# A change to a kernel

A Trainium2 kernel in raw Bass. Each change is traced through the code before it is run; then its result is given, and at the end why.

## The inputs

From the reference program:

~~~python
kernel_name = 'mk_gnn_resnorm_d1_gnn_r64_a9a081'
_drawn_inputs = setup_inputs
def setup_inputs(seed: int=0):
    np.random.seed(seed)
    _w = jnp.asarray
    def _rec_inputs():
        import jax
        import jax.numpy as jnp
        _gk = jax.random.key(seed)
        x = -0.000202 + 1 * jax.random.normal(jax.random.fold_in(_gk, 1), (100000, 64), jnp.float32)
        src = jax.random.randint(jax.random.fold_in(_gk, 2), (50000,), 0, 100000, jnp.int32)
        dst = jax.random.randint(jax.random.fold_in(_gk, 3), (50000,), 0, 100000, jnp.int32)
        _o = jnp.argsort(dst, stable=True)
        src = src[_o]
        dst = dst[_o]
        edge_attr_32 = -8.62073e-06 + 0.999901 * jax.random.normal(jax.random.fold_in(_gk, 12), (50000, 32), jnp.float32)
        return (x, src, dst, edge_attr_32)
    x, src, dst, edge_attr_32 = _rec_inputs()
    def _L0_gnn_setup():
        import jax, jax.numpy as jnp
        import numpy as np
        IN_DIM, E_DIM, OUT_DIM = (64, 32, 64)
        N_NODES, N_EDGES = (100000, 15625)
        NEG_SLOPE = 0.2
        key = jax.random.key(seed)
        ks = jax.random.split(key, 9)
        gain = float(np.sqrt(2.0))
        def xavier(k, shape):
            fan_out, fan_in = shape
            std = gain * np.sqrt(2.0 / (fan_in + fan_out))
            return jax.random.normal(k, shape, dtype=jnp.float32) * std
        nfeats = jax.random.normal(ks[0], (N_NODES, IN_DIM), dtype=jnp.float32)
        efeats = jax.random.normal(ks[1], (N_EDGES, E_DIM), dtype=jnp.float32)
        src = jax.random.randint(ks[2], (N_EDGES,), 0, N_NODES, dtype=jnp.int32)
        dst = jax.random.randint(ks[3], (N_EDGES,), 0, N_NODES, dtype=jnp.int32)
        proj_w = xavier(ks[4], (OUT_DIM, IN_DIM + E_DIM))
        attn_w = xavier(ks[5], (1, 2 * IN_DIM))
        attn_b = jnp.zeros((1,), dtype=jnp.float32)
        apply_w = xavier(ks[6], (OUT_DIM, IN_DIM + OUT_DIM))
        apply_b = jnp.zeros((OUT_DIM,), dtype=jnp.float32)
        return {'nfeats': nfeats, 'efeats': efeats, 'src': src, 'dst': dst, 'proj_w': proj_w, 'attn_w': attn_w, 'attn_b': attn_b, 'apply_w': apply_w, 'apply_b': apply_b}
    _L0_gnn_all = _L0_gnn_setup()
    _L0_gnn_in = {k: v for k, v in _L0_gnn_all.items() if k in ('proj_w', 'attn_w', 'attn_b', 'apply_w', 'apply_b')}
    del _L0_gnn_all
    return {'x': x, 'src': src, 'dst': dst, 'edge_attr_32': edge_attr_32, 'L0_gnn_proj_w': _L0_gnn_in['proj_w'], 'L0_gnn_attn_w': _L0_gnn_in['attn_w'], 'L0_gnn_attn_b': _L0_gnn_in['attn_b'], 'L0_gnn_apply_w': _L0_gnn_in['apply_w'], 'L0_gnn_apply_b': _L0_gnn_in['apply_b']}
def setup_inputs(seed=0):
    import zlib
    import numpy as np
    out = dict(_drawn_inputs(seed))
    spreads = {'L0_gnn_apply_b': (0.0, 0.1)}
    factors = {}
    for name, (base, spread) in spreads.items():
        noise = np.random.default_rng([zlib.crc32(name.encode()), seed]).standard_normal(out[name].shape)
        drawn = base * np.exp(spread * noise) if base else spread * noise
        out[name] = jnp.asarray(drawn.astype(out[name].dtype))
    for name, factor in factors.items():
        out[name] = (out[name] * factor).astype(out[name].dtype)
    return out
~~~

## The kernel

This version passes the check below. Parts that the changes do not touch are left out, as marked.

~~~python
import concourse.bass as bass
from concourse import mybir
from contextlib import ExitStack
FP32, BF16, I32 = mybir.dt.float32, mybir.dt.bfloat16, mybir.dt.int32
ALU, ACT, AX = mybir.AluOpType, mybir.ActivationFunctionType, mybir.AxisListType
# ... lines 6 to 12 stand in the diff
LAST_NODES = N_NODES - (NW - 1) * NPB
RING = 12
NSB = -(-NQ // 4)
WC = -(-NSB * 16 // 80) * 16
# ... lines 17 to 22 stand in the diff
def gnn_kernel(nc, x, src, dst, ef, proj_w, attn_w, attn_b, apply_w, apply_b, out):
    ef_scratch = nc.dram_tensor("ef_scratch", (NWP, P * FE), FP32, kind="Internal").ap()
# ... lines 25 to 30 stand in the diff
            return ctx.enter_context(nc.sbuf_tensor(name, shape, dt))
        def sem(name):
            return ctx.enter_context(nc.semaphore(name))
        bank = [ctx.enter_context(nc.psum_tensor(f"bank{i}", [P, 512], FP32)) for i in range(8)]
        iota_i = sb("iota_i", [P, NWP], I32)
        ident = sb("ident", [P, P])
        order_i = sb("order_i", [P, PW], I32)
        order = sb("order", [P, PW])
        node_i = sb("node_i", [P, 2], I32)
        node_id = sb("node_id", [P, 2])
        base_i = sb("base_i", [P, 5], I32)
        base = sb("base", [P, 5])
# ... lines 43 to 48 stand in the diff
        eps_col = sb("eps_col", [P, 1])
        proj_sb = sb("proj_sb", [F, FV])
        a1_twice = sb("a1_twice", [F, 2 * F])
        a2_sb = sb("a2_sb", [F, F])
        a2_t = sb("a2_t", [F, F])
        edge_w = sb("edge_w", [FV, P])
        node_w = sb("node_w", [P, 2 * F])
        attn_dst = sb("attn_dst", [P, PW])
        attn_b_col = sb("attn_b_col", [P, 1])
# ... lines 58 to 63 left out
        bias3 = sb("bias3", [3, 8 * F], BF16)
# ... lines 65 to 67 left out
        parity = sb("parity", [P, NWP, 2])
        src_col = sb("src_col", [P, NWP], I32)
        links = sb("links", [16, NSB, 3, P + 1], BF16)
        same = links[:, :, 0, :]
        apart = links[:, :, 1, :]
# ... lines 73 to 78 stand in the diff
        last_node = sb("last_node", [P, 1])
        block_key = sb("block_key", [P, 1])
        chunk_begin = sb("chunk_begin", [P, 1])
        chunk_edge = sb("chunk_edge", [P, 1])
# ... lines 83 to 123 left out
        def sb_early(name, shape, dt=FP32):
            return early.enter_context(nc.sbuf_tensor(name, shape, dt))
# ... lines 126 to 137 left out
        win_src_i = sb_early("win_src_i", [WC, 5, P], I32)
        win_src = sb_early("win_src", [WC, 5, P])
        win_dst = win_src
        local = sb_early("local", [WC, 5, P])
        local16 = sb_early("local16", [WC, 5, P], BF16)
# ... lines 143 to 151 stand in the diff
        span_i = sb("span_i", [P, NW], I32)
        rest = sb("rest", [P, NW])
        n_chunks = sb("n_chunks", [P, NW])
        ones_row = sb("ones_row", [P, NW])
        chunks_to = sb("chunks_to", [P, NW])
# ... lines 157 to 181 left out
        scale = sb("scale", [PW, 2])
# ... lines 183 to 197 left out
        vt_ps = bank[0][0:FV, :].rearrange("p (w e) -> p w e", w=4)
        xt_ps = bank[1][:, 0:4 * PW].rearrange("p (w n) -> p w n", w=4)
        y_ps = bank[2][:, 0:4 * (F + 1)].rearrange("p (w f) -> p w f", w=4)
# ... lines 201 to 206 stand in the diff
        s_iota = sem("s_iota")
        s_weights = [sem(f"s_weights{i}") for i in range(11)]
        s_ds = sem("s_ds")
# ... lines 210 to 233 left out
        s_gath = [sem(f"s_gath{i}") for i in range(RING)]
        s_ef = [sem(f"s_ef{i}") for i in range(RING)]
        s_x = [sem(f"s_x{i}") for i in range(RING)]
        s_loc = [sem(f"s_loc{i}") for i in range(4)]
        s_tr = sem("s_tr")
        s_cp = sem("s_cp")
        s_ys = sem("s_ys")
        s_ycp = sem("s_ycp")
        s_hot_t = sem("s_hot_t")
        s_parts = sem("s_parts")
# ... lines 244 to 256 left out
        s_stat = sem("s_stat")
        s_var = sem("s_var")
        s_ln = sem("s_ln")
# ... lines 260 to 265 stand in the diff
        s_fix = sem("s_fix")
        s_where = sem("s_where")
        s_c_src = sem("s_c_src")
# ... lines 269 to 301 left out
        def all_stored(eng):
            for slot in range(3):
                n = len(range(slot, NQ, 3))
                extra = NW - 4 * (NQ - 1) - 1 if (NQ - 1) % 3 == slot else 0
                eng.wait_ge(s_store[slot], 16 * (n + extra + 1))
# ... lines 307 to 323 left out
        def _(sp):
            for slot in range(3):
                sp.sem_inc(s_store[slot], 16)
            sp.sem_inc(s_norm, 4)
            sp.dma_start(dst_rows_i[:], dst.rearrange("(q e) -> q e", e=RE)).then_inc(s_weights[0], 16)
            sp.wait_ge(s_pad, 1)
            sp.dma_start(prev_i[1:RQ, :], dst[0:(RQ - 1) * RE].rearrange("(q e) -> q e", e=RE)[:, RE - 1:RE],
                         allow_slow_non_contiguous=True).then_inc(s_weights[1], 16)
# ... lines 332 to 335 left out
            sp.dma_start(edge_w[0:F, F:F + 1], attn_w[:, 0:F].rearrange("o f -> f o"),
                         allow_slow_non_contiguous=True).then_inc(s_weights[7], 16)
            sp.dma_start(attn_dst[0:F, 0:1], attn_w[:, F:2 * F].rearrange("o f -> f o"),
                         allow_slow_non_contiguous=True).then_inc(s_weights[8], 16)
            sp.dma_start(attn_dst[F:P, 1:2], attn_w[:, F:2 * F].rearrange("o f -> f o"),
                         allow_slow_non_contiguous=True).then_inc(s_weights[8], 16)
            sp.dma_start(attn_b_col[:], attn_b.unsqueeze(0).to_broadcast([P, 1])).then_inc(s_weights[9], 16)
            sp.dma_start(bias_f[:], apply_b.unsqueeze(0).to_broadcast([3, F])).then_inc(s_weights[10], 16)
            sp.wait_ge(s_starts, 1)
            sp.dma_start(first_scratch.rearrange("(c p) -> p c", c=5), first_edge[:],
                         allow_slow_non_contiguous=True).then_inc(s_first_out, 16)
            def edge_features(c):
                sp.wait_ge(s_wef, 16 * (c + 1))
                sp.dma_start(ef_scratch[c * WC:(c + 1) * WC, :], win_ef[:]).then_inc(s_wef_out, 16)
# ... lines 350 to 360 left out
            sp.dma_start(first_row[:], first_scratch.unsqueeze(0).to_broadcast([P, NWP])).then_inc(s_first_row, 16)
            def load(q, j):
# ... lines 363 to 366 left out
                if isinstance(q, int) and q == NQ - 1:
                    for w in range(NW - 4 * (NQ - 1)):
                        g = 4 * q + w
                        n_here = min(NPB, N_NODES - g * NPB)
                        sp.dma_start(x_sb[0:n_here // 2, j, w, :],
                                     x[g * NPB:g * NPB + n_here, :].rearrange("(p j) f -> p (j f)", j=2)
                                     ).then_inc(s_x[j], 16)
                else:
                    sp.dma_start(x_sb[:, j, :, :],
                                 x[bass.ds(q * (4 * NPB), 4 * NPB), :].rearrange("(w p j) f -> p w (j f)", w=4, j=2)
                                 ).then_inc(s_x[j], 16)
# ... lines 378 to 381 left out
                sp.dma_start(pair_b[:, j % 4, :],
                             pair_scratch[bass.ds(q * 4, 4), :].rearrange("w e -> (w e)").unsqueeze(0)
                             .to_broadcast([PW, 4 * P])).then_inc(s_loc[j % 4], 16)
            def step(q, j, i):
                if isinstance(q, int) and q in (4, 6, 8, 10):
# ... lines 387 to 392 stand in the diff
                    slot = (j - 13) % 3
                    sp.wait_ge(s_norm, m + 5)
                    if isinstance(m, int) and m == NQ - 1:
                        for w in range(NW - 4 * (NQ - 1)):
                            g = 4 * m + w
                            n_here = min(NPB, N_NODES - g * NPB)
                            sp.dma_start(out[g * NPB:g * NPB + n_here, :].rearrange("(p j) f -> p (j f)", j=2),
                                         out_sb[0:n_here // 2, slot, 2 * w:2 * w + 2, :]
                                         .rearrange("p c f -> p (c f)")).then_inc(s_store[slot], 16)
                    else:
                        sp.dma_start(out[bass.ds(m * (4 * NPB), 4 * NPB), :]
                                     .rearrange("(w p j) f -> p w (j f)", w=4, j=2),
                                     out_sb[:, slot, :, :].rearrange("p (w j) f -> p w (j f)", w=4)
                                     ).then_inc(s_store[slot], 16)
            load(0, 0)
            quads(sp, step, NQ - 1 + 13)
            all_stored(sp)
        @block.gpsimd
        def _(pool):
            nc.gpsimd.iota(iota_i[:, 0:P], pattern=[[1, P]], base=0, channel_multiplier=-1).then_inc(s_iota, 1)
# ... lines 413 to 418 stand in the diff
            pool.wait_ge(s_starts, 1)
            def edge_features(c):
                ge(pool, s_wef_out, 16 * c)
                pool.indirect_dma_start(out=win_ef[:], out_offset=None,
                                        in_=ef.rearrange("a b -> (a b)").unsqueeze(0),
                                        in_offset=bass.IndirectOffsetOnAxis(ap=start_ef[:, c:c + 1], axis=1)
                                        ).then_inc(s_wef, 16)
            edge_features(0)
            for c in range(5):
                pool.indirect_dma_start(out=win_src_i[:, c, :], out_offset=None, in_=src.unsqueeze(0),
                                        in_offset=bass.IndirectOffsetOnAxis(ap=start_i[:, c:c + 1], axis=1)
                                        ).then_inc(s_wsrc, 16)
            for c in range(5):
                pool.indirect_dma_start(out=win_dst_i[:, c, :], out_offset=None, in_=dst.unsqueeze(0),
                                        in_offset=bass.IndirectOffsetOnAxis(ap=start_i[:, c:c + 1], axis=1)
                                        ).then_inc(s_wdst, 16)
            def step(q, j, i):
# ... lines 436 to 441 left out
                ge(pool, s_tr, q - RING + 1)
                part(pool)
                for w in range(4):
                    pool.indirect_dma_start(out=v_sb[:, j, w, 0:F], out_offset=None, in_=x,
                                            in_offset=bass.IndirectOffsetOnAxis(
# ... lines 447 to 452 stand in the diff
                edge = pool.value_load(chunk_i[0:1, 0:1], min_val=0, max_val=N_EDGES - P)
                node = pool.value_load(chunk_i[0:1, 1:2], min_val=0, max_val=N_NODES - NPB)
                pool.dma_start(c_src[:], src[bass.ds(edge, P)].unsqueeze(1),
                               allow_slow_non_contiguous=True).then_inc(s_c_src, 16)
                pool.dma_start(c_x[:], x[bass.ds(node, NPB), :].rearrange("(p j) f -> p (j f)", j=2)
                               ).then_inc(s_c_x, 16)
                pool.dma_start(c_v[:, F:FV], ef[bass.ds(edge, P), :]).then_inc(s_c_ef, 16)
                pool.wait_ge(s_c_src, g * 16 + 16)
                part(pool)
                pool.indirect_dma_start(out=c_v[:, 0:F], out_offset=None, in_=x,
                                        in_offset=bass.IndirectOffsetOnAxis(ap=c_src[:, 0:1], axis=0)
# ... lines 464 to 475 left out
        def _(act):
            nc.scalar.preload_act_table_set("natural_log_exp_and_others")
            def step(q, j, i):
                a, m = q - 1, q - 13
                if is_quad(a):
                    act.wait_ge(s_ys, a + 1)
                    nc.scalar.copy(y_sb[:, (j - 1) % RING, :, :], y_ps).then_inc(s_ycp, 1)
                if is_quad(q):
# ... lines 484 to 487 left out
                    nc.scalar.copy(xt_sb[:, j, :, :], xt_ps).then_inc(s_cp, 1)
                    if j % 6 == 5 and not (isinstance(q, int) and q + 7 >= NQ):
                        act.wait_ge(s_setup, 1)
                        nc.scalar.copy(src_now[:, j // 6, :], src_col[:, bass.ds((q + 7) * 4, 24)]).then_inc(s_src, 1)
                if is_pair_step(q, j):
                    t, at = i * 6 + (j - 12) // 2, (j - 12) % 4
                    act.wait_ge(s_var, t * 3 + 3)
                    nc.scalar.activation(ln_var[:, at:at + 2, :], var64[:, at:at + 2, :], ACT.Ln,
                                         bias=eps_col[0:PW, :], scale=1.0 / F).then_inc(s_ln, 1)
                if is_pair_step(q, j):
                    act.wait_ge(s_ln, t * 2 + 1)
                    nc.scalar.activation(rstd[:, at:at + 2, :], ln_var[:, at:at + 2, :], ACT.Exp,
                                         scale=-0.5).then_inc(s_ln, 1)
                if is_quad(m):
                    act.wait_ge(s_shift, i * 6 + (j - 13) // 2 + 1)
                    slot, n = slot_round(j, i, 13, 3)
                    act.wait_ge(s_store[slot], 16 * n)
                    for b in range(8):
                        last = nc.scalar.activation(out_sb[:, slot, b, :], r_sb[:, (j - 13) % 4, b, :], ACT.Identity,
                                                    bias=shift[:, (j - 13) % 4, b:b + 1],
                                                    scale=rstd[:, (j - 13) % 4, b:b + 1])
                    last.then_inc(s_norm, 1)
                if is_batch_step(q, j, 3):
                    k = i * 3 + (j - 6) // 4
# ... lines 512 to 517 stand in the diff
                nc.scalar.activation(scale[:], drop[:], ACT.Exp)
                for half in range(2):
                    last = nc.scalar.activation(c_exp[:, half, :], c_logit[:, half, :], ACT.Exp,
                                                bias=minus_max[:, half:half + 1])
                last.then_inc(s_c_exp, 1)
# ... lines 523 to 526 left out
                nc.scalar.activation(c_rstd[:], c_ln[:], ACT.Exp, scale=-0.5).then_inc(s_c_rstd, 1)
            repair(act, fix)
        @block.tensor
        def _(pe):
# ... lines 531 to 535 left out
            nc.tensor.transpose(bank[0][:, 64:128], a1_twice[:], ident[0:F, 0:F]).then_inc(s_wt, 1)
            pe.wait_ge(s_a2t, 1)
            pe.wait_ge(s_weights[3], 16)
            nc.tensor.matmul(bank[1][0:FV, 0:F], proj_sb[:], a2_t[:], start=True, stop=True).then_inc(s_ew, 1)
# ... lines 540 to 549 left out
            nc.tensor.transpose(bank[3][:, 0:WC], win_src[:, 4, :], ident[0:WC, 0:WC]).then_inc(s_src_t, 1)
# ... lines 551 to 553 left out
            nc.tensor.transpose(bank[2][:, 0:WC], local[:, 4, :], ident[0:WC, 0:WC]).then_inc(s_loc_t, 1)
            pe.wait_ge(s_setup, 1)
            def step(q, j, i):
                a, b, c = q - 1, q - 2, q - 9
                if is_quad(a):
                    pe.wait_ge(s_cp, a + 1)
# ... lines 560 to 565 left out
                    for w in range(4):
                        at = 256 * ((j - 1) % 2) + 2 * w
                        last = nc.tensor.matmul(bank[5][0:PW, at:at + PW],
                                                xt_sb[:, (j - 1) % RING, w, :], attn_dst[:], start=True, stop=True)
                    last.then_inc(s_ys, 1)
                if is_quad(b):
                    pe.wait_ge(s_parts, b * 4 + 4)
# ... lines 573 to 576 left out
                    for w in range(4):
                        last = nc.tensor.matmul(ds_ps[:, kd, 4 * ((j - 2) % 4) + w, :],
# ... lines 579 to 581 left out
                    last.then_inc(s_score, 1)
                if is_batch_step(q, j, 3):
# ... lines 584 to 586 left out
                    nc.tensor.transpose(row_ps, logit_l[:], ident[:]).then_inc(s_row, 1)
                if is_batch_step(q, j, 5):
# ... lines 589 to 591 left out
                    nc.tensor.transpose(weight_ps, weight[:], ident[0:16, 0:16])
                    nc.tensor.transpose(sum_ps, seg_sum[:], ident[0:16, 0:16]).then_inc(s_col, 1)
                if is_quad(q):
                    pe.wait_ge(s_gath[j], i * 64 + 64)
                    pe.wait_ge(s_ef[j], i * 16 + 16)
# ... lines 597 to 603 stand in the diff
                if is_quad(c):
                    h = h_ps[(j - 9) % 2]
                    ge(pe, s_r, c - 1)
                    nc.tensor.matmul(h[0:PW, :], ones3[:, 0:PW], bias3[:], start=True, stop=False)
                    for w in range(4):
                        at = w * 2 * F
                        nc.tensor.matmul(h[0:PW, at:at + 2 * F], xt_sb[:, (j - 9) % RING, w, :], node_w[:],
                                         start=False, stop=False)
                        if w == 0:
                            pe.wait_ge(s_hot, c + 1)
                        last = nc.tensor.matmul(h[0:PW, at:at + 2 * F], hot[:, (j - 9) % 2, w, :],
# ... lines 615 to 621 stand in the diff
            def fix(g):
                pe.wait_ge(s_c_x, g * 16 + 16)
                nc.tensor.transpose(bank[1][:, 0:PW], c_x[:], ident[0:PW, 0:PW])
                pe.wait_ge(s_c_gath, g * 16 + 16)
                pe.wait_ge(s_c_ef, g * 16 + 16)
                nc.tensor.transpose(bank[1][0:FV, P:2 * P], c_v[:], ident[:]).then_inc(s_c_tr, 1)
# ... lines 628 to 635 left out
                for half in range(2):
                    last = nc.tensor.transpose(bank[1][:, half * PW:(half + 1) * PW], c_weight[:, half, :],
                                               ident[0:PW, 0:PW])
                last.then_inc(s_c_wt, 1)
                pe.wait_ge(s_c_wcp, g + 1)
                for half in range(2):
                    last = nc.tensor.matmul(bank[4][0:PW, half * F:(half + 1) * F], c_weight_t[:, half, :], c_y[:],
                                            start=True, stop=True)
                last.then_inc(s_c_z, 1)
            repair(pe, fix)
        @block.vector
        def _(dve):
            steps = [0]
            def done(ins):
                steps[0] += 1
                ins.then_inc(s_ds, 1)
                dve.wait_ge(s_ds, steps[0])
            nc.vector.memset(prev_i[:], -1)
            nc.vector.memset(edge_w[:], 0.0)
            nc.vector.memset(attn_dst[:], 0.0).then_inc(s_pad, 1)
            nc.vector.memset(ones_col[:], 1.0)
            dve.wait_ge(s_iota, 1)
# ... lines 658 to 664 stand in the diff
            nc.vector.tensor_copy(part_f[:], part_i[:])
            nc.vector.tensor_copy(starts[:], iota_i[:])
            for s in range(2):
# ... lines 668 to 672 left out
            nc.vector.tensor_tensor(holds[:], holds[:], above_last[:], ALU.subtract).then_inc(s_holds, 1)
# ... lines 674 to 691 left out
            nc.vector.tensor_scalar(start_ef[:], start_f[:], float(FE), None, ALU.mult).then_inc(s_starts, 1)
# ... lines 693 to 700 left out
            for k in range(3):
                last = nc.vector.tensor_scalar(pick[:, k:k + 1], part_f[0:3, :], float(k), None, ALU.is_equal)
# ... lines 703 to 718 left out
            for c in range(5):
                last = nc.vector.tensor_scalar(local[:, c, :], win_dst[:, c, :], base[0:WC, c:c + 1], -1.0,
                                               ALU.subtract, ALU.max)
            done(last)
            nc.vector.tensor_scalar(local[:], local[:], float(NPB), None, ALU.min).then_inc(s_local, 1)
            dve.wait_ge(s_local, 1)
            nc.vector.tensor_copy(local16[:], local[:]).then_inc(s_local16, 1)
# ... lines 726 to 734 left out
            done(nc.vector.tensor_copy(pair_col_i[:], local_col[:]))
            done(nc.vector.tensor_scalar(pair_col_i[:], pair_col_i[:], 1, None, ALU.arith_shift_right))
            done(nc.vector.tensor_copy(pair_col[:], pair_col_i[:]))
# ... lines 738 to 746 stand in the diff
                                                 ALU.subtract))
                elif n == 2:
# ... lines 749 to 769 stand in the diff
                                                 accum_out=block_no[:]))
                    then(nc.vector.tensor_scalar(block_node[:], block_no[:], float(NPB), None, ALU.mult))
                elif n == 2:
                    then(nc.vector.tensor_scalar(rest[:], starts[:, 0:NW], block_node[:], None, ALU.is_equal))
                elif n == 3:
# ... lines 775 to 777 left out
                else:
                    nc.vector.tensor_scalar(chunk_node[:], block_node[:], float(N_NODES - NPB), None, ALU.min)
                    then(nc.vector.scalar_tensor_tensor(chunk_begin[:], chunk_no[:], float(P), block_key[:],
                                                        ALU.mult, ALU.add))
                    nc.vector.tensor_scalar(chunk_no[:], chunk_no[:], 1.0, None, ALU.add)
# ... lines 783 to 788 stand in the diff
                                             ALU.is_equal))
                nc.vector.tensor_scalar(apart, same, -1.0, 1.0, ALU.mult, ALU.add)
                done(nc.vector.tensor_scalar(wall, same, -1.0, BIG, ALU.add, ALU.mult))
            def step(q, j, i):
# ... lines 793 to 803 stand in the diff
                    k, at = i * 6 + (j - 12) // 2, (j - 12) % 4
                    mine = [v[:, at:at + 2, :] for v in (halves, mean2, moment, spread, var64)]
                    if n == 1:
# ... lines 807 to 817 left out
                    else:
                        dve.wait_ge(s_var, k * 3 + 2)
                        nc.vector.tensor_tensor(mine[4], mine[3], mine[2], ALU.add).then_inc(s_var, 1)
                if j % 2 == 1 and is_quad(q - 13):
                    k, at = i * 6 + (j - 13) // 2, (j - 13) % 4
                    dve.wait_ge(s_ln, k * 2 + 2)
                    nc.vector.scalar_tensor_tensor(shift[:, at:at + 2, :], mean2[:, at:at + 2, :], -0.5,
                                                   rstd[:, at:at + 2, :], ALU.mult, ALU.mult).then_inc(s_shift, 1)
# ... lines 826 to 832 left out
                if is_quad(c):
                    kc, at = (j - 9) // 4, 4 * ((j - 9) % 4)
                    dve.wait_ge(s_alpha, i * 3 + kc + 1)
                    nc.vector.tensor_tensor(y2[:, (j - 9) % 2, :, :, :],
# ... lines 837 to 839 left out
                                            ALU.mult).then_inc(s_hot, 1)
                variance(2)
                if is_quad(a):
                    slot, n = slot_round(j, i, 1, 4)
                    dve.wait_ge(s_loc[slot], n * 16)
                    ge(dve, s_score, a - 1)
                    nc.vector.tensor_scalar(hot_t[:, (j - 1) % 2, :], pair_b[:, slot, :], part_f[0:PW, :], None,
                                            ALU.is_equal).then_inc(s_hot_t, 1)
                variance(3)
                if is_quad(e):
                    dve.wait_ge(s_h, e + 1)
                    dve.wait_ge(s_norm, e + 1)
                    nc.vector.scalar_tensor_tensor(r_sb[:, (j - 10) % 4, :, :].rearrange("p c f -> p (c f)"),
                                                   h_ps[(j - 10) % 2][0:PW, :], 0.0,
                                                   x_sb[:, (j - 10) % RING, :, :].rearrange("p w f -> p (w f)"),
                                                   ALU.max, ALU.add).then_inc(s_r, 1)
# ... lines 856 to 858 left out
                def moments(first, end):
# ... lines 860 to 865 left out
                    if end == 8:
                        last.then_inc(s_stat, 1)
                def split(n):
                    if not is_quad(a):
                        return
                    if n == 0:
                        dve.wait_ge(s_ys, a + 1)
                        nc.vector.tensor_copy(part16[0], scores).then_inc(s_parts, 1)
                        return
                    dve.wait_ge(s_parts, a * 4 + n)
# ... lines 876 to 1089 left out
~~~

## The check

Each version is built for the chip and then run in the instruction-level simulator with its race detector on. The run must end, and the outputs must be finite and agree with the reference within bounds. A version can fail by a data race, a semaphore race, a deadlock, NaN or inf, wrong values, a read of memory that it has not written, or a refusal by the build. The simulator fills memory that was never written with NaN and refuses most reads of bytes that still belong to an earlier tile. The race detector takes semaphore waits and drains, with what follows from them, as order. Queue order serves between TensorE's matmuls and transposes, except in the row-tile case below; on another engine it does not order a compute instruction's write after an earlier compute instruction's read, whatever the distance. It also counts as data races, when nothing orders them, two engines on one PSUM bank and 32-partition quadrant, reads included; two matmuls from different row tiles of one tiling mode into one bank and quadrant; and two Pool instructions in which different Q7 cores both read or both write the same 16 partitions, the cores being counted from each operand's start partition. A wait on an engine's compute instruction covers its earlier compute instructions. Most reads of SBUF or PSUM bytes last written under another tensor's name are refused, padding included.

## Change 1, to the kernel above

~~~diff
--- before.py
+++ after.py
@@ -6,7 +6,7 @@
 P = 128
 N_NODES, N_EDGES, F, FE = 100000, 50000, 64, 32
 FV = F + FE
-NPB = 192
+NPB = 224
 PW = NPB // 2
 NW = -(-N_NODES // NPB)
 NQ = -(-NW // 4)
@@ -17,6 +17,8 @@
 NWP = 5 * WC
 RE = 400
 RQ = N_EDGES // RE
+OT = 2
+NO_NODE = 2 * N_NODES
 BIG = 1.0e30
 EPS = 1.0e-5
 LEAK = 0.2
@@ -25,6 +27,7 @@
     pair_scratch = nc.dram_tensor("pair_scratch", (NWP, P), BF16, kind="Internal").ap()
     local_scratch = nc.dram_tensor("local_scratch", (NWP, P), BF16, kind="Internal").ap()
     first_scratch = nc.dram_tensor("first_scratch", (NWP,), FP32, kind="Internal").ap()
+    margin_scratch = nc.dram_tensor("margin_scratch", (NWP,), FP32, kind="Internal").ap()
     ctx = ExitStack()
     with ctx:
         def sb(name, shape, dt=FP32):
@@ -43,6 +46,8 @@
         starts = sb("starts", [P, NWP])
         part_i = sb("part_i", [P, 1], I32)
         part_f = sb("part_f", [P, 1])
+        slot_i = sb("slot_i", [P, OT], I32)
+        slot = sb("slot", [P, OT])
         pair_col_i = iota_i
         ones_col = sb("ones_col", [P, 1])
         ones3 = sb("ones3", [3, P], BF16)
@@ -73,6 +78,10 @@
         wall = links[:, :, 2, :]
         links_now = sb("links_now", [16, 3, P + 1], BF16)
         first_row = sb("first_row", [P, NWP])
+        margin = sb("margin", [WC, 5])
+        margin_row = sb("margin_row", [P, NWP])
+        o_edge = sb("o_edge", [P, OT], I32)
+        o_valid = sb("o_valid", [P, OT])
         chunk_no = sb("chunk_no", [P, 1])
         block_no = sb("block_no", [P, 1])
         block_node = sb("block_node", [P, 1])
@@ -143,9 +152,43 @@
         pair_i = win_dst_i
         pair16 = sb_early("pair16", [WC, 5, P], BF16)
         batch_local = sb_early("batch_local", [16, NSB, P], BF16)
+        like_last = sb_early("like_last", [WC, 5, P])
         start_ef = sb_early("start_ef", [WC, 5], I32)
         win_ef = sb_early("win_ef", [WC, P * FE])
         early.close()
+        over = sb("over", [P, NW])
+        o_to = sb("o_to", [P, NW])
+        o_key = sb("o_key", [P, NW])
+        hard = sb("hard", [P, NW])
+        o_block = sb("o_block", [P, OT])
+        o_node = sb("o_node", [P, OT])
+        o_from = sb("o_from", [P, OT])
+        o_src = sb("o_src", [P, OT], I32)
+        o_dst_i = sb("o_dst_i", [P, OT], I32)
+        o_dst = sb("o_dst", [P, OT])
+        o_row_i = sb("o_row_i", [P, OT], I32)
+        o_wide = sb("o_wide", [P, OT, P])
+        o_v = sb("o_v", [P, OT, FV])
+        o_x = sb("o_x", [P, OT, F])
+        o_vt = sb("o_vt", [FV, OT, P])
+        o_xt = sb("o_xt", [F, OT, P])
+        o_mask = sb("o_mask", [P, OT, OT * P])
+        o_wall = sb("o_wall", [P, OT, OT * P])
+        o_logit = sb("o_logit", [P, OT])
+        o_leaky = sb("o_leaky", [P, OT])
+        o_max = sb("o_max", [P, OT])
+        o_drop = sb("o_drop", [P, OT])
+        o_weight = sb("o_weight", [P, OT])
+        o_yw = sb("o_yw", [P, OT, F + 1])
+        o_node_part = sb("o_node_part", [P, OT, F])
+        o_rcp = sb("o_rcp", [P, OT])
+        o_h = sb("o_h", [P, OT, F])
+        o_r = sb("o_r", [P, OT, F])
+        o_stats = sb("o_stats", [P, OT, 6])
+        o_moments = sb("o_moments", [P, OT, 2])
+        o_ln = sb("o_ln", [P, OT])
+        o_rstd = sb("o_rstd", [P, OT])
+        o_out = sb("o_out", [P, OT, F])
         n_edges = sb("n_edges", [P, NW])
         crowded = sb("crowded", [P, NW])
         begin = sb("begin", [P, NW])
@@ -201,6 +244,12 @@
         h_ps = [bank[3], bank[4]]
         sd_ps = bank[5][0:PW, :].rearrange("p (r c) -> p r c", r=2)[:, :, 0:8]
         ds_ps = bank[6][:, 0:288].rearrange("p (r w c) -> p r w c", r=3, w=16)
+        o_vt_ps = bank[0][0:FV, 0:OT * P]
+        o_xt_ps = bank[0][0:F, OT * P:2 * OT * P]
+        o_prod_ps = bank[1].rearrange("p (t c) -> p t c", t=OT)
+        o_z_ps = bank[2][:, 0:OT * P].rearrange("p (t c) -> p t c", t=OT)
+        o_key_ps = bank[5][:, 0:OT * P]
+        o_logit_ps = bank[5][:, OT * P:2 * OT * P]
         row_ps = bank[7][0:16, 0:P]
         weight_ps = bank[7][:, P:P + 16]
         sum_ps = bank[7][:, P + 16:P + 32]
@@ -260,6 +309,30 @@
         s_shift = sem("s_shift")
         s_norm = sem("s_norm")
         s_store = [sem(f"s_store{i}") for i in range(3)]
+        s_margin = sem("s_margin")
+        s_margin_out = sem("s_margin_out")
+        s_margin_row = sem("s_margin_row")
+        s_o_edge = sem("s_o_edge")
+        s_o_src = sem("s_o_src")
+        s_o_dst = sem("s_o_dst")
+        s_o_ef = sem("s_o_ef")
+        s_o_vx = sem("s_o_vx")
+        s_o_x = sem("s_o_x")
+        s_o_key = sem("s_o_key")
+        s_o_key_row = sem("s_o_key_row")
+        s_o_tr = sem("s_o_tr")
+        s_o_cp = sem("s_o_cp")
+        s_o_prod = sem("s_o_prod")
+        s_o_logit = sem("s_o_logit")
+        s_o_logit_row = sem("s_o_logit_row")
+        s_o_max = sem("s_o_max")
+        s_o_exp = sem("s_o_exp")
+        s_o_yw = sem("s_o_yw")
+        s_o_z = sem("s_o_z")
+        s_o_var = sem("s_o_var")
+        s_o_ln = sem("s_o_ln")
+        s_o_out = sem("s_o_out")
+        s_o_store = sem("s_o_store")
         s_first_out = sem("s_first_out")
         s_first_row = sem("s_first_row")
         s_total = sem("s_total")
@@ -387,6 +460,14 @@
                     edge_features(q // 2 - 1)
                 if isinstance(q, int) and q == RING - 1:
                     sp.wait_ge(s_wef_out, 80)
+                if isinstance(q, int) and q == 3:
+                    sp.wait_ge(s_margin, 1)
+                    sp.dma_start(margin_scratch.rearrange("(c p) -> p c", c=5), margin[:],
+                                 allow_slow_non_contiguous=True).then_inc(s_margin_out, 16)
+                if isinstance(q, int) and q == 5:
+                    sp.wait_ge(s_margin_out, 16)
+                    sp.dma_start(margin_row[:], margin_scratch.unsqueeze(0).to_broadcast([P, NWP])
+                                 ).then_inc(s_margin_row, 16)
                 load(q + 1, (j + 1) % RING)
                 m = q - 13
                 if is_quad(m):
@@ -413,6 +494,7 @@
             nc.gpsimd.iota(order_i[:], pattern=[[1, PW]], base=0, channel_multiplier=0).then_inc(s_iota, 1)
             nc.gpsimd.iota(node_i[:], pattern=[[1, 2]], base=0, channel_multiplier=2).then_inc(s_iota, 1)
             nc.gpsimd.iota(base_i[:], pattern=[[NPB * WC, 5]], base=0, channel_multiplier=NPB).then_inc(s_iota, 1)
+            nc.gpsimd.iota(slot_i[:], pattern=[[P, OT]], base=0, channel_multiplier=1).then_inc(s_iota, 1)
             nc.gpsimd.iota(part_i[:], pattern=[[0, 1]], base=0, channel_multiplier=1).then_inc(s_iota, 1)
             pool.wait_ge(s_ident, 1)
             nc.gpsimd.iota(iota_i[:], pattern=[[NPB, NWP]], base=0, channel_multiplier=0).then_inc(s_iota, 1)
@@ -447,6 +529,35 @@
                                                 ap=src_now[:, j // 6, 4 * (j % 6) + w:4 * (j % 6) + w + 1], axis=0)
                                             ).then_inc(s_gath[j], 16)
             quads(pool, step, NQ - 1)
+            pool.wait_ge(s_o_edge, 1)
+            for t in range(OT):
+                pool.indirect_dma_start(out=o_dst_i[:, t:t + 1], out_offset=None, in_=dst.unsqueeze(1),
+                                        in_offset=bass.IndirectOffsetOnAxis(ap=o_edge[:, t:t + 1], axis=0)
+                                        ).then_inc(s_o_dst, 16)
+                pool.indirect_dma_start(out=o_src[:, t:t + 1], out_offset=None, in_=src.unsqueeze(1),
+                                        in_offset=bass.IndirectOffsetOnAxis(ap=o_edge[:, t:t + 1], axis=0)
+                                        ).then_inc(s_o_src, 16)
+            for t in range(OT):
+                pool.indirect_dma_start(out=o_v[:, t, F:FV], out_offset=None, in_=ef,
+                                        in_offset=bass.IndirectOffsetOnAxis(ap=o_edge[:, t:t + 1], axis=0)
+                                        ).then_inc(s_o_ef, 16)
+            pool.wait_ge(s_o_dst, 16 * OT)
+            for t in range(OT):
+                pool.indirect_dma_start(out=o_x[:, t, :], out_offset=None, in_=x,
+                                        in_offset=bass.IndirectOffsetOnAxis(ap=o_dst_i[:, t:t + 1], axis=0)
+                                        ).then_inc(s_o_x, 16)
+            pool.wait_ge(s_o_src, 16 * OT)
+            for t in range(OT):
+                pool.indirect_dma_start(out=o_v[:, t, 0:F], out_offset=None, in_=x,
+                                        in_offset=bass.IndirectOffsetOnAxis(ap=o_src[:, t:t + 1], axis=0)
+                                        ).then_inc(s_o_vx, 16)
+            pool.wait_ge(s_o_out, 1)
+            all_stored(pool)
+            for t in range(OT):
+                pool.indirect_dma_start(out=out, out_offset=bass.IndirectOffsetOnAxis(ap=o_row_i[:, t:t + 1], axis=0),
+                                        in_=o_out[:, t, :], in_offset=None, bounds_check=N_NODES - 1,
+                                        oob_is_err=False).then_inc(s_o_store, 16)
+            pool.wait_ge(s_o_store, 16 * OT)
             def fix(g):
                 pool.wait_ge(s_where, g + 1)
                 part(pool)
@@ -512,6 +623,18 @@
                     act.wait_ge(s_soft, k * 6 + 3)
                     ge(act, s_col, k)
                     nc.scalar.activation(weight[:], shifted[:], ACT.Exp).then_inc(s_exp, 1)
+                if isinstance(q, int) and q == NQ + 4:
+                    act.wait_ge(s_o_tr, 1)
+                    nc.scalar.copy(o_vt[:].rearrange("p t e -> p (t e)"), o_vt_ps)
+                    nc.scalar.copy(o_xt[:].rearrange("p t e -> p (t e)"), o_xt_ps).then_inc(s_o_cp, 1)
+                if isinstance(q, int) and q == NQ + 7:
+                    act.wait_ge(s_o_max, 1)
+                    nc.scalar.activation(o_weight[:], o_drop[:], ACT.Exp).then_inc(s_o_exp, 1)
+                if isinstance(q, int) and q == NQ + 10:
+                    act.wait_ge(s_o_var, 1)
+                    nc.scalar.activation(o_ln[:], o_moments[:, :, 1], ACT.Ln, bias=eps_col[:]).then_inc(s_o_ln, 1)
+                    act.wait_ge(s_o_ln, 1)
+                    nc.scalar.activation(o_rstd[:], o_ln[:], ACT.Exp, scale=-0.5).then_inc(s_o_ln, 1)
             quads(act, step, NQ - 1 + 13)
             def fix(g):
                 act.wait_ge(s_c_max, g + 1)
@@ -597,7 +720,8 @@
                     ge(pe, s_cp, q)
                     for w in range(4):
                         nc.tensor.transpose(vt_ps[:, w, :], v_sb[:, j, w, :], ident[:])
-                    pe.wait_ge(s_x[j], i * 16 + 16)
+                    rows = NW - 4 * (NQ - 1) if isinstance(q, int) and q == NQ - 1 else 1
+                    pe.wait_ge(s_x[j], i * 16 + 16 * rows)
                     for w in range(4):
                         last = nc.tensor.transpose(xt_ps[:, w, :], x_sb[:, j, w, :], ident[0:PW, 0:PW])
                     last.then_inc(s_tr, 1)
@@ -615,7 +739,50 @@
                                                 y2[:, (j - 9) % 2, w, :, :].rearrange("p j f -> p (j f)"),
                                                 start=False, stop=(w == 3))
                     last.then_inc(s_h, 1)
+                if isinstance(q, int) and q == NQ + 3:
+                    pe.wait_ge(s_parts, 4 * NQ)
+                    pe.wait_ge(s_o_key, 1)
+                    for t in range(OT):
+                        last = nc.tensor.transpose(o_key_ps[:, t * P:(t + 1) * P], o_wide[:, t, :], ident[:])
+                    last.then_inc(s_o_key_row, 1)
+                if isinstance(q, int) and q == NQ + 4:
+                    pe.wait_ge(s_cp, NQ)
+                    pe.wait_ge(s_o_ef, 16 * OT)
+                    pe.wait_ge(s_o_vx, 16 * OT)
+                    pe.wait_ge(s_o_x, 16 * OT)
+                    for t in range(OT):
+                        nc.tensor.transpose(o_vt_ps[:, t * P:(t + 1) * P], o_v[:, t, :], ident[:])
+                    for t in range(OT):
+                        last = nc.tensor.transpose(o_xt_ps[:, t * P:(t + 1) * P], o_x[:, t, :], ident[:])
+                    last.then_inc(s_o_tr, 1)
+                if isinstance(q, int) and q == NQ + 5:
+                    pe.wait_ge(s_o_cp, 1)
+                    for t in range(OT):
+                        nc.tensor.matmul(o_prod_ps[:, t, 0:F], o_vt[:, t, :], edge_w[:, 0:F], start=True, stop=True)
+                        nc.tensor.matmul(o_prod_ps[:, t, F:F + 1], o_vt[:, t, :], edge_w[:, F:F + 1],
+                                         start=True, stop=False)
+                        nc.tensor.matmul(o_prod_ps[:, t, F:F + 1], o_xt[:, t, :], attn_dst[0:F, 0:1],
+                                         start=False, stop=True)
+                        nc.tensor.matmul(o_prod_ps[:, t, F + 1:2 * F + 1], o_xt[:, t, :], node_w[0:F, 0:F],
+                                         start=True, stop=False)
+                        last = nc.tensor.matmul(o_prod_ps[:, t, F + 1:2 * F + 1], ones3[:, 0:P], bias3[:, 0:F],
+                                                start=False, stop=True)
+                    last.then_inc(s_o_prod, 1)
+                if isinstance(q, int) and q == NQ + 6:
+                    pe.wait_ge(s_o_logit, 1)
+                    for t in range(OT):
+                        last = nc.tensor.transpose(o_logit_ps[:, t * P:(t + 1) * P], o_wide[:, t, :], ident[:])
+                    last.then_inc(s_o_logit_row, 1)
+                if isinstance(q, int) and q == NQ + 8:
+                    pe.wait_ge(s_ycp, NQ)
+                    pe.wait_ge(s_o_yw, 1)
+                    for t in range(OT):
+                        for u in range(OT):
+                            last = nc.tensor.matmul(o_z_ps[:, t, 0:F + 1], o_mask[:, u, t * P:(t + 1) * P],
+                                                    o_yw[:, u, :], start=(u == 0), stop=(u == OT - 1))
+                    last.then_inc(s_o_z, 1)
             quads(pe, step, NQ - 1 + 9)
+            pe.wait_ge(s_o_out, 1)
             pe.wait_ge(s_cp, NQ)
             pe.wait_ge(s_parts, 4 * NQ)
             pe.wait_ge(s_r, NQ)
@@ -658,7 +825,8 @@
             nc.vector.tensor_copy(ident[:], iota_i[:, 0:P]).then_inc(s_ident, 1)
             dve.wait_ge(s_ident, 1)
             nc.vector.tensor_scalar(ident[:], ident[:], 0.0, None, ALU.is_equal).then_inc(s_ident, 1)
-            dve.wait_ge(s_iota, 6)
+            dve.wait_ge(s_iota, 7)
+            nc.vector.tensor_copy(slot[:], slot_i[:])
             nc.vector.tensor_copy(order[:], order_i[:])
             nc.vector.tensor_copy(node_id[:], node_i[:])
             nc.vector.tensor_copy(base[:], base_i[:])
@@ -738,9 +906,13 @@
             done(nc.vector.scalar_tensor_tensor(parity[:, :, 1], pair_col[:], -2.0, local_col[:],
                                                 ALU.mult, ALU.add))
             nc.vector.tensor_scalar(parity[:, :, 0], parity[:, :, 1], -1.0, 1.0, ALU.mult, ALU.add)
+            done(nc.vector.tensor_tensor(like_last[:], local[:], local[:, :, P - 1:P].to_broadcast([WC, 5, P]),
+                                         ALU.is_equal))
+            nc.vector.tensor_reduce(margin[:], like_last[:], AX.X, ALU.add).then_inc(s_margin, 1)
             def chunk_table(n):
                 if n == 1:
                     dve.wait_ge(s_first_row, 16)
+                    dve.wait_ge(s_margin_row, 16)
                     nc.vector.memset(ones_row[:], 1.0)
                     nc.vector.tensor_copy(begin[:], first_row[:, 0:NW])
                     done(nc.vector.tensor_tensor(n_edges[:], first_row[:, 1:NW + 1], first_row[:, 0:NW],
@@ -749,21 +921,48 @@
                     nc.vector.tensor_copy(begin[:, NW - 1:NW], first_row[:, NW - 2:NW - 1])
                     done(nc.vector.tensor_scalar(crowded[:], n_edges[:], float(P), None, ALU.is_gt))
                 elif n == 3:
+                    done(nc.vector.scalar_tensor_tensor(over[:], n_edges[:], float(-P), margin_row[:, 0:NW],
+                                                        ALU.add, ALU.add))
+                elif n == 4:
+                    done(nc.vector.tensor_tensor(over[:], over[:], crowded[:], ALU.mult))
+                elif n == 5:
+                    done(nc.vector.tensor_tensor_scan(o_to[:], ones_row[:], over[:], 0.0, ALU.mult, ALU.add))
+                elif n == 6:
+                    nc.vector.tensor_tensor(o_key[:], first_row[:, 1:NW + 1], o_to[:], ALU.subtract)
+                    done(nc.vector.tensor_scalar(hard[:], o_to[:], float(OT * P), None, ALU.is_gt))
+                elif n == 7:
+                    done(nc.vector.tensor_tensor(hard[:], hard[:], crowded[:], ALU.mult))
+                elif n == 8:
                     done(nc.vector.scalar_tensor_tensor(span_i[:], first_row[:, 1:NW + 1], float(P - 1), begin[:],
                                                         ALU.add, ALU.subtract))
-                elif n == 4:
+                elif n == 9:
                     done(nc.vector.tensor_scalar(span_i[:], span_i[:], 7, None, ALU.arith_shift_right))
-                elif n == 5:
-                    done(nc.vector.tensor_tensor(n_chunks[:], span_i[:], crowded[:], ALU.mult))
-                elif n == 6:
+                elif n == 10:
+                    done(nc.vector.tensor_tensor(n_chunks[:], span_i[:], hard[:], ALU.mult))
+                elif n == 11:
                     done(nc.vector.tensor_tensor_scan(chunks_to[:], ones_row[:], n_chunks[:], 0.0, ALU.mult,
                                                       ALU.add))
                     nc.vector.tensor_copy(total_i[:], chunks_to[:, NW - 1:NW]).then_inc(s_total, 1)
-                elif n == 7:
+                elif n == 12:
                     done(nc.vector.tensor_tensor(rest[:], n_chunks[:], chunks_to[:], ALU.subtract))
-                elif n == 8:
+                elif n == 13:
                     nc.vector.memset(chunk_no[:], 0.0)
                     done(nc.vector.scalar_tensor_tensor(key[:], rest[:], float(P), begin[:], ALU.mult, ALU.add))
+                elif n == 14:
+                    for t in range(OT):
+                        done(nc.vector.tensor_scalar(over[:], o_to[:], slot[:, t:t + 1], None, ALU.is_le, ALU.add,
+                                                     accum_out=o_block[:, t:t + 1]))
+                    nc.vector.tensor_scalar(o_valid[:], o_block[:], float(NW), None, ALU.is_lt)
+                    done(nc.vector.tensor_scalar(o_node[:], o_block[:], float(NPB), None, ALU.mult))
+                elif n == 15:
+                    for t in range(OT):
+                        done(nc.vector.scalar_tensor_tensor(over[:], starts[:, 0:NW], o_node[:, t:t + 1], o_key[:],
+                                                            ALU.is_equal, ALU.mult))
+                        done(nc.vector.tensor_reduce(o_from[:, t:t + 1], over[:], AX.X, ALU.add))
+                elif n == 16:
+                    done(nc.vector.tensor_tensor(o_from[:], o_from[:], slot[:], ALU.add))
+                    nc.vector.tensor_scalar(o_edge[:], o_from[:], float(N_EDGES - 1), None, ALU.min
+                                            ).then_inc(s_o_edge, 1)
             def where(then, n):
                 if n == 1:
                     then(nc.vector.tensor_scalar(rest[:], chunks_to[:], chunk_no[:], None, ALU.is_le, ALU.add,
@@ -783,6 +982,63 @@
                     then(nc.vector.tensor_scalar(chunk_edge[:], chunk_begin[:], float(N_EDGES - P), None, ALU.min))
                     nc.vector.tensor_copy(chunk_i[:, 0:1], chunk_edge[:])
                     nc.vector.tensor_copy(chunk_i[:, 1:2], chunk_node[:]).then_inc(s_where, 1)
+            def crowded_edges(n):
+                if n == 2:
+                    dve.wait_ge(s_o_dst, 16 * OT)
+                    done(nc.vector.tensor_copy(o_dst[:], o_dst_i[:]))
+                    done(nc.vector.scalar_tensor_tensor(o_dst[:], o_dst[:], float(-NO_NODE), o_valid[:],
+                                                        ALU.add, ALU.mult))
+                    done(nc.vector.tensor_scalar(o_dst[:], o_dst[:], float(NO_NODE), None, ALU.add))
+                    nc.vector.tensor_copy(o_row_i[:], o_dst[:])
+                    nc.vector.tensor_copy(o_wide[:], o_dst[:].unsqueeze(2).to_broadcast([P, OT, P])
+                                          ).then_inc(s_o_key, 1)
+                elif n == 4:
+                    dve.wait_ge(s_o_key_row, 1)
+                    for t in range(OT):
+                        last = nc.vector.tensor_scalar(o_mask[:, t, :], o_key_ps, o_dst[:, t:t + 1], None,
+                                                       ALU.is_equal)
+                    done(last)
+                    done(nc.vector.tensor_scalar(o_wall[:], o_mask[:], -1.0, BIG, ALU.add, ALU.mult))
+                elif n == 5:
+                    dve.wait_ge(s_o_prod, 1)
+                    done(nc.vector.tensor_scalar(o_logit[:], o_prod_ps[:, :, F], attn_b_col[:], None, ALU.add))
+                    nc.vector.tensor_copy(o_node_part[:], o_prod_ps[:, :, F + 1:2 * F + 1])
+                    done(nc.vector.scalar_tensor_tensor(o_leaky[:], o_logit[:], LEAK, o_logit[:],
+                                                        ALU.mult, ALU.max))
+                    nc.vector.tensor_copy(o_wide[:], o_leaky[:].unsqueeze(2).to_broadcast([P, OT, P])
+                                          ).then_inc(s_o_logit, 1)
+                elif n == 6:
+                    dve.wait_ge(s_o_logit_row, 1)
+                    done(nc.vector.tensor_tensor(o_wall[:], o_wall[:],
+                                                 o_logit_ps.unsqueeze(1).to_broadcast([P, OT, OT * P]), ALU.add))
+                    done(nc.vector.tensor_reduce(o_max[:], o_wall[:], AX.X, ALU.max))
+                    nc.vector.tensor_tensor(o_drop[:], o_leaky[:], o_max[:], ALU.subtract).then_inc(s_o_max, 1)
+                elif n == 7:
+                    dve.wait_ge(s_o_exp, 1)
+                    for t in range(OT):
+                        nc.vector.tensor_scalar(o_yw[:, t, 0:F], o_prod_ps[:, t, 0:F], o_weight[:, t:t + 1], None,
+                                                ALU.mult)
+                    nc.vector.tensor_copy(o_yw[:, :, F], o_weight[:]).then_inc(s_o_yw, 1)
+                elif n == 9:
+                    dve.wait_ge(s_o_z, 1)
+                    done(nc.vector.reciprocal(o_rcp[:], o_z_ps[:, :, F]))
+                    for t in range(OT):
+                        last = nc.vector.scalar_tensor_tensor(o_h[:, t, :], o_z_ps[:, t, 0:F], o_rcp[:, t:t + 1],
+                                                              o_node_part[:, t, :], ALU.mult, ALU.add)
+                    done(last)
+                    done(nc.vector.scalar_tensor_tensor(o_r[:], o_h[:], 0.0, o_x[:], ALU.max, ALU.add))
+                    for t in range(OT):
+                        last = nc.vector.bn_stats(o_stats[:, t, :], o_r[:, t, :])
+                    done(last)
+                    for t in range(OT):
+                        last = nc.vector.bn_aggr(o_moments[:, t, :], o_stats[:, t, :])
+                    last.then_inc(s_o_var, 1)
+                elif n == 11:
+                    dve.wait_ge(s_o_ln, 2)
+                    for t in range(OT):
+                        last = nc.vector.tensor_scalar(o_out[:, t, :], o_r[:, t, :], o_moments[:, t, 0:1],
+                                                       o_rstd[:, t:t + 1], ALU.subtract, ALU.mult)
+                    last.then_inc(s_o_out, 1)
             def link():
                 dve.wait_ge(s_batch_local, 16)
                 done(nc.vector.tensor_tensor(same[:, :, 1:P], batch_local[:, :, 1:P], batch_local[:, :, 0:P - 1],
@@ -793,11 +1049,13 @@
                 a, c, e = q - 1, q - 9, q - 10
                 if isinstance(q, int) and q == 3:
                     link()
-                if isinstance(q, int) and 3 < q < RING:
-                    chunk_table(q - 3)
-                if isinstance(q, int) and q == RING - 1:
+                if isinstance(q, int) and 8 <= q < 2 * RING:
+                    chunk_table(q - 7)
+                if isinstance(q, int) and q == 2 * RING - 1:
                     for n in range(1, 6):
                         where(done, n)
+                if isinstance(q, int) and NQ + 2 <= q:
+                    crowded_edges(q - NQ)
                 def variance(n):
                     if not is_pair_step(q, j):
                         return
~~~

### Trace

1. The diff, hunk by hunk.
- Constants: NPB 192→224. PW=112, NW=447, NQ=112, LAST_NODES=96, NSB=28, WC=96, NWP=480. OT=2 and NO_NODE=200000 are new.
- DRAM `margin_scratch`; persistent `slot_i`, `slot`, `margin`, `margin_row`, `o_edge`, `o_valid`.
- `like_last` joins the early group; `over`, `o_to`, `o_key`, `hard` and the `o_*` tensors come after `early.close()`.
- PSUM views: `o_vt_ps`/`o_xt_ps` bank 0, `o_prod_ps` bank 1, `o_z_ps` bank 2, `o_key_ps`/`o_logit_ps` bank 5.
- 24 semaphores.
- SP: margin store at q=3, broadcast load at q=5.
- Pool: a seventh iota; gathers for crowded edges, then a scatter to `out`.
- ACT: copies at NQ+4, Exp at NQ+7, Ln/Exp at NQ+10.
- PE: `s_x` wait scaled by `rows`; added work at NQ+3, +4, +5, +6, +8; a wait on `s_o_out`.
- DVE: `s_iota` 7, margin reduction, `chunk_table` with 16 stages at q=8..23, `where` at q=23, `crowded_edges(q - NQ)` from NQ+2.

2. Geometry. `xt_ps` takes 4·112=448 of 512 columns. The bank 5 destination matmul ends at 256+6+112=374. Local indices reach 224, which bf16 holds exactly. NQ=112 is a whole number of batches of four, and NSB·16=448 ≤ 480. The last copy into `src_now` is at q=107, columns 456 to 479, inside 480. These fit.

3. Last quad. SP issues 447−444=3 loads on `s_x[j]`. For q=111, j=3 and i=9: 144 from earlier rounds plus 48 gives 192. `rows`=3 makes PE wait for 9·16+48=192. Without this hunk PE would have passed at 160. For stores, slot 111%3=0 and `extra`=2 match three stores. The counts agree.

4. Iota count. The added `slot_i` iota makes seven before `s_ident` gates the Pool's rewrite of `iota_i`, if the earlier wait of 6 was exact; `dve.wait_ge(s_iota, 7)` follows it.

5. Margin path. DVE increments `s_margin` during setup; SP waits for it at q=3, waits `s_margin_out` 16 at q=5, and DVE reads `margin_row` at q=8 after `s_margin_row` 16. `like_last` is closed by `done` before the reduction. No cycle is visible here, since SP's step-number waits on `s_norm` begin only at q=13.

6. Slot arithmetic. `over` = n_edges−128+margin, zeroed where not crowded; the scan gives the end slot of each block, and `o_key + slot` names the last edges of the block. The margin includes the cut node's edges in the window, so a node is redone whole. Beyond 256 slots `hard` sends the block to the chunk repair, which follows the scatter on Pool (`s_o_store`, 32). Empty slots get destination 200000, which `bounds_check` drops. The values look sound.

7. Aliasing. The late tensors take bytes of the closed early group, and `win_ef` is in use until about SP's q=11 while DVE writes `ones_row`, `begin`, `n_edges` from q=8. The new late tensors before `n_edges` come to about 18.4 KB, so `ones_row` ends near 31 KB. The printed early tensors before `win_ef` are 19,988 bytes, but lines 126 to 137 add an unknown amount. Whether they meet cannot be decided from the printed lines.

8. Tail ordering, DVE against PE. DVE calls `crowded_edges(q - NQ)` near the top of `step`, ahead of `def variance(n)` and ahead of `if is_quad(c)`, which ends in `.then_inc(s_hot, 1)` with c=q−9. PE's added blocks stand after its `if is_quad(c)`, which contains `pe.wait_ge(s_hot, c + 1)`, also with c=q−9. Can a stage on DVE wait for a PE block with the same q?

9. Stage 2, DVE at NQ+2: waits `s_o_dst` 32 from Pool gathers, which need `s_o_edge` (DVE, q=23) and the end of Pool's quads. Then `s_o_key` rises. PE at NQ+3: `s_parts` 4·NQ was completed on DVE by q=NQ. Its own `s_hot` wait is for c=NQ−6, produced by DVE at step NQ+3. DVE has no added wait on PE in steps NQ+2 and NQ+3 (n=3 has no branch). The transposes run.

10. Stage 4, DVE at q=116: `dve.wait_ge(s_o_key_row, 1)`, from PE at q=115. PE's q=115 needs `s_hot` 107, for c=106, which DVE raised in its q=115. So this is one step behind and passes. DVE then goes on through q=116, raising `s_hot` to 108 (c=107). PE at q=116 can finish and ACT copies `o_vt` and `o_xt`.

11. Stage 5, DVE at q=117: n=5, first line `dve.wait_ge(s_o_prod, 1)`. At this moment `s_hot` has counted c=0..107, so it is 108. The only printed increment of `s_o_prod` is on PE, under `q == NQ + 5`, thus q=117, after PE's `is_quad(c)` block. There c=108, which is below NQ=112, so the block runs and its w=0 trip issues `pe.wait_ge(s_hot, 109)`.

12. Who could bring `s_hot` to 109? The printed increment is the DVE one in `is_quad(c)` of step q=117, which follows `crowded_edges(5)` on the same engine. DVE waits for PE's `s_o_prod`; PE, in its in-order stream, waits for DVE's `s_hot`. Neither can move. Could DVE be one quad ahead in numbering? Its line is `a, c, e = q - 1, q - 9, q - 10` and PE's is `a, b, c = q - 1, q - 2, q - 9`; ring indices `(j - 9) % 2` agree. An extra `s_hot` increment in unseen lines would defeat the wait `c + 1` for every quad, so none is to be assumed.

13. Could PE's order be different? The Trainium skill's TensorE page says the queue only pulls LDWEIGHTS ahead and that MATMULs start and complete in program order; a semaphore wait earlier in the stream is not passed by the later `o_prod` matmuls. So no schedule avoids the cycle.

14. Remaining stages. Stage 6 has the same shape: DVE's `s_o_logit_row` wait at q=118 against PE's q=118 block behind `s_hot` 110. Stage 9 waits for PE's NQ+8, one step back, and stage 11 for ACT's NQ+10, so those would pass. The PE wait on `s_o_out` before its repair is harmless in itself.

15. Weighing. The cycle at q=117 is certain on every schedule. The aliasing race with `win_ef` in step 7 would come earlier in time, but nothing printed shows the overlap. A refusal by the build is not indicated by any operand examined. The forecast is a hang: DVE on `s_o_prod` ≥ 1 and PE on `s_hot` ≥ 109 should block each other for ever.

Verdict before the run: it deadlocks (chance of passing: 4 in 100).

### Result

The version deadlocked.

~~~text
DeadlockException: Deadlock detected!
simulate(): machine quiescent with 47 timeline(s) still parked — deadlock:
  core 0 I-1404: parked on SemWait { wait: SyncWait { sync_type: semaphore, id: 226, ant_name: Some("s_o_out"), wait_mode: sem_ge_imm, wait_value: Some(1), wait_reg: None }, receive_overhead_ns: 8 }
  core 0 I-2357: parked on SemWait { wait: SyncWait { sync_type: semaphore, id: 199, ant_name: Some("s_shift"), wait_mode: sem_ge_imm, wait_value: Some(53), wait_reg: None }, receive_overhead_ns: 4 }
  core 0 I-4331: parked on SemWait { wait: SyncWait { sync_type: semaphore, id: 193, ant_name: Some("s_hot"), wait_mode: sem_ge_imm, wait_value: Some(109), wait_reg: None }, receive_overhead_ns: 29 }
[cut]
~~~

## Trying a fix

Steps 11 and 12 found it: I-4331's `s_hot` 109 is PE at q=117. I-2357's `s_shift` 53 is ACT there, also behind `crowded_edges(5)`. Stages 6 and 7 repeat the slip (`s_hot` 110, `s_shift` 54). The call must follow both increments. The message is cut.

~~~diff
--- before.py
+++ after.py
@@ -1055,6 +1055,4 @@
                     for n in range(1, 6):
                         where(done, n)
-                if isinstance(q, int) and NQ + 2 <= q:
-                    crowded_edges(q - NQ)
                 def variance(n):
                     if not is_pair_step(q, j):
@@ -1097,4 +1095,6 @@
                                             alpha[:, kc % 3, at:at + 4, :].unsqueeze(3).to_broadcast([P, 4, 2, F]),
                                             ALU.mult).then_inc(s_hot, 1)
+                if isinstance(q, int) and NQ + 2 <= q:
+                    crowded_edges(q - NQ)
                 variance(2)
                 if is_quad(a):
~~~

DVE now raises `s_shift` and `s_hot` before each stage's wait, so stages 5 and 6 get PE's same-step results and stage 7 gets ACT's `s_o_exp`. Stages 4, 9 and 11 wait one step back. No count or allocation changes. The hang may have hidden a race: two scatters may write one `out` row without order. A pass is somewhat more likely than not. Chance of passing: 62 in 100.

The patched version passed the check.

The run confirms that the cycles are gone; the patched version was not run on a chip. It cures the fault: every stage stays, no wait is added, and only the place of the call changes. "The call must follow both increments" holds for one call kept in its step, since stages 5 and 6 need `s_hot` first and stage 7 needs `s_shift`; running the stages a step later could serve too. The two scatters into `out` remain unordered between themselves, and the run reported no race there.

## Why change 1 failed

The rule comes from the code: a wait must not precede, on its engine, an increment that the awaited signal needs. Before the change no `crowded_edges` wait stood between these engines, and TensorE's `is_quad(c)` block was fed with nothing of the added work ahead of `s_hot`. A chip would hang too, since the Trainium skill's TensorE page says MATMULs start and complete in program order and VectorE's queue is strict FIFO.

The trace in hindsight. The forecast of a hang was right, and steps 11 and 12 decided it. Two printed steps are false in details that do not touch the verdict. Step 4 puts seven iotas before the Pool's wait on `s_ident`, but with `slot_i` six stand there, and the rewrite of `iota_i` behind that wait is the seventh. Step 5 has DVE read `margin_row` at q=8; only the wait on `s_margin_row` stands there, and the first read is in stage 3 of `chunk_table`, at q=10. Step 14 rightly names a second cycle at q=118 but passes over stage 7, whose wait on `s_o_exp` meets ScalarE's wait for `s_shift` at q=119. Step 7 left the `win_ef` overlap open because of left-out lines; the patched version keeps that layout and passed, which speaks against a race there.

To carry over. When work is spliced into software-pipelined steps, check for each new wait whether its producer stands, directly or through other engines, behind a wait that this engine satisfies only later in its own stream.
